# A change to a kernel

A Trainium2 kernel in raw Bass. Each change is traced through the code before it is run; then its result is given, and at the end why.

## The inputs

From the reference program:

~~~python
kernel_name = 'mk_recurrent_d2_jaxref_r8_8e7c6c'
~~~

The reference program's inputs, by name, type and shape:

~~~text
L0_attn_x: float32 [1, 2048, 128]
L0_attn_Wq: float32 [128, 128]
L0_attn_bq: float32 [128]
L0_attn_Wk: float32 [128, 128]
L0_attn_bk: float32 [128]
L0_attn_Wv: float32 [128, 128]
L0_attn_bv: float32 [128]
L0_ffn_Wqkv: float32 [384, 128]
L0_ffn_bqkv: float32 [384]
L0_ffn_Wo: float32 [128, 128]
L0_ffn_bo: float32 [128]
L0_ffn_g1: float32 [128]
L0_ffn_be1: float32 [128]
L0_ffn_g2: float32 [128]
L0_ffn_be2: float32 [128]
L0_ffn_Wg: float32 [8, 128]
L0_ffn_W1: float32 [8, 128, 512]
L0_ffn_b1: float32 [8, 512]
L0_ffn_W2: float32 [8, 512, 128]
L0_ffn_b2: float32 [8, 128]
L1_attn_W_qkv: float32 [128, 384]
L1_attn_W_out: float32 [128, 128]
L1_ffn_g1: float32 [128]
L1_ffn_g2: float32 [128]
L1_ffn_Wq: float32 [128, 128]
L1_ffn_Wkc: float32 [32, 128]
L1_ffn_Wvc: float32 [32, 128]
L1_ffn_Wo: float32 [128, 128]
L1_ffn_Wr: float32 [8, 128]
L1_ffn_expert_bias: float32 [8]
L1_ffn_sW1: float32 [128, 128]
L1_ffn_sW2: float32 [128, 128]
L1_ffn_sW3: float32 [128, 128]
L1_ffn_eW1: float32 [8, 128, 128]
L1_ffn_eW2: float32 [8, 128, 128]
L1_ffn_eW3: float32 [8, 128, 128]
~~~

## The kernel

This version passes the check below. Parts that the changes do not touch are left out, as marked.

~~~python
from contextlib import ExitStack
import concourse.bass as bass
from concourse import mybir
P = 128
T = 2048
NT = T // P
D = 128
F32 = mybir.dt.float32
F32R = mybir.dt.float32r
BF16 = mybir.dt.bfloat16
I32 = mybir.dt.int32
U32 = mybir.dt.uint32
# ... lines 13 to 16 left out
F0 = 512
FC0 = F0 // P
GROUP = 4
WINDOWS = -(-(NT + E0 - 1) // GROUP) * GROUP
GROUPS = WINDOWS // GROUP
# ... lines 22 to 66 left out
    def take(self, *shape):
        words = 1
        for d in shape:
            words *= d
        assert self.at + words <= self.size, (self.at, words, self.size)
        a = self.tensor[:, self.at:self.at + words]
        self.at += words
        names = "abcd"[:len(shape)]
        if len(shape) == 1:
            return a
        return a.rearrange(f"p ({' '.join(names)}) -> p {' '.join(names)}", **dict(zip(names, shape)))
class Link:
    def __init__(self, engine, sem):
        self.engine, self.sem, self.n = engine, sem, 0
# ... lines 81 to 94 left out
def over_tiles(engine, tile, ahead):
    tile(0, 0, first=True, more=ahead < NT)
    tile(1, 1)
    with engine.Fori(1, NT // 2 - 1) as j:
        for parity in range(2):
            tile(j * 2 + parity, parity)
    tile(NT - 2, 0, more=ahead < 2)
    tile(NT - 1, 1, more=False)
# ... lines 103 to 121 left out
def bass_recurrent_two_layers(nc, A, out):
    with ExitStack() as ctx:
        def sb(name, shape, dt=F32):
            return ctx.enter_context(nc.sbuf_tensor(name, shape, dt))
        def sem(name):
            return ctx.enter_context(nc.semaphore(name))
        ps = ctx.enter_context(nc.psum_tensor("ps", [P, 8, 512], F32))
# ... lines 129 to 131 left out
        region = Region(sb("region", [P, REGION]), REGION)
# ... lines 133 to 146 left out
        b1_col = sb("b1_col", [P, E0, FC0])
        w1 = region.take(E0, F0)
        w2 = region.take(E0, FC0, D)
        b2_row = region.take(E0, D)
        ident = sb("ident", [P, P])
        ones = sb("ones", [P, P])
        before = sb("before", [P, P])
        causal = sb("causal", [P, P])
        zeros = sb("zeros", [P, D])
        amask = sb("amask", [P, CS])
        mask4 = sb("mask4", [P, HG])
        ident_b = sb("ident_b", [P, P], BF16)
        amask_b = sb("amask_b", [P, CS], BF16)
        head_blocks = sb("head_blocks", [P, D])
        pair_ones = sb("pair_ones", [P, VZ])
        stats = sb("stats", [P, NT, 6])
        mv = sb("mv", [P, NT, 2])
        vare = sb("vare", [P, NT])
        mhalf = sb("mhalf", [P, NT])
        rstd = sb("rstd", [P, NT])
        lg = sb("lg", [P, NT, E0])
        best = sb("best", [P, NT])
        down_e = sb("down_e", [P, NT, E0])
        onehot = sb("onehot", [P, E0, NT])
        rank = sb("rank", [P, E0, NT])
        upto = sb("upto", [P, E0, NT])
        scanmask = sb("scanmask", [P, E0, NT])
        cnt_i = sb("cnt_i", [P, E0], I32)
        pad = sb("pad", [P, E0])
        end = sb("end", [P, E0])
        base = sb("base", [P, E0])
        slot_f = sb("slot_f", [P, NT])
        slot = sb("slot", [P, NT], U32)
        wstart = sb("wstart", [P, WINDOWS, E0])
        wcmp = sb("wcmp", [P, WINDOWS, E0])
        wexp_f = sb("wexp_f", [P, WINDOWS])
        wexp = sb("wexp", [P, WINDOWS], I32)
        xg = region.take(GROUP, D)
        overlay = region.at
        prob = region.take(2, T)
        probT = region.take(2, 512)
        rmax = sb("rmax", [P, NT])
        nmax = sb("nmax", [P, NT])
        rsum = sb("rsum", [P, NT])
# ... lines 191 to 197 stand in the diff
        yT = xn[:, :, :].rearrange("p t d -> p (t d)")
        wl1 = sb("wl1", [P, 3 * D + D + (D + 2 * DM) + D + E1])
        wq1, wk1, wv1, wout1, wmq, wmo, wr = (wl1[:, a:b] for a, b in cuts([D, D, D, D, D + 2 * DM, D, E1]))
        e13 = sb("e13", [P, ES, 2 * D])
        e2 = sb("e2", [P, ES, D])
        rg1_col = sb("rg1_col", [P, 1])
        rows1 = sb("rows1", [P, D + E1])
        rg2_row, eb_row = (rows1[:, a:b] for a, b in cuts([D, E1]))
        msq = sb("msq", [P, NT])
        rstdq = sb("rstdq", [P, NT])
        shift = sb("shift", [P, NT])
        each_group = [slice(TG * g, TG * (g + 1)) for g in range(NG)]
        region.reset()
        sm = region.take(2, H1, CS)
        p1T = region.take(H1 // 2, P)
        q1T = region.take(T)
        qk = region.take(2, 512)
        region.reset(8192)
        vz = region.take(2, 4 * GC, VZ)
        k4 = region.take(2, GC, HG, CS)
        xsum = region.take(NC)
        xcum = region.take(NC)
        cums = region.take(2, NC)
        mx1 = region.take(2, H1)
        rden = region.take(2 * P)
        kraw = region.take(512)
        region.reset(16384)
        qkv = region.take(NT, D + 2 * DM)
        ka = region.take(NT, M_ROWS)
        crossT = region.take(T)
        qtile2 = region.take(2, HM, M_ROWS)
        o1T = y[:, :, :].rearrange("p t d -> p (t d)")
        region.reset()
        om = region.take(NT, D)
        sp = region.take(SUM_RING, HM * P)
        mxp = region.take(HM, MU // HM)
        negm = region.take(HM)
        oT = region.take(HM * P)
        ol = region.take(HM, DM)
        rsm = region.take(HM)
        region.reset(6144)
        pm = region.take(HELD, 2 * HM * P)
        qmr = sb("qmr", [P, 4, HM * P], F32R)
        qm, qr = qmr[:, 0:2, :], qmr[:, 2:4, :]
        kr = sb("kr", [P, T], F32R)
        ehl = sb("ehl", [P, 2 * ES, 2 * D], F32R)
        xh, xl = kr, qmr
        eh = [ehl[:, e, :] for e in range(ES)]
        el = [ehl[:, ES + e, :] for e in range(ES)]
        region.reset(NT * D)
        lg1 = region.take(NT, E1)
        rw = region.take(NT, E1)
        top1 = region.take(NT, 8)
        topi1 = region.take(NT, 8).bitcast(U32)
        mrow = region.take(NT)
        w12 = region.take(2, NT)
        ix12 = region.take(2, NT)
        iota1 = region.take(NT, E1)
        comb = region.take(NT, ES)
        ctmp = region.take(NT, E1)
        sg = region.take(2, CH)
        h1T = region.take(2, CH)
        s_x = [sem(f"s_x{g}") for g in range(NG)]
        s_w0 = sem("s_w0"); s_rows0 = sem("s_rows0"); s_wexp = sem("s_wexp")
        s_const = sem("s_const"); s_zero = sem("s_zero"); s_zeroed = sem("s_zeroed")
        dve_step = sem("dve_step"); pool_step = sem("pool_step"); act_step = sem("act_step")
        var_ready = [sem(f"var{n}_ready") for n in range(5)]
        rstd_ready = [sem(f"rstd{n}_ready") for n in range(5)]
        xn_ready = sem("xn_ready")
        d_filled = sem("d_filled"); d_drained = sem("d_drained")
        a_filled = sem("a_filled"); a_drained = sem("a_drained")
        y0_ready = sem("y0_ready"); yn_ready = sem("yn_ready")
        y_ready = sem("y_ready"); onehot_ready = sem("onehot_ready")
# ... lines 271 to 277 stand in the diff
        s_w1 = sem("s_w1")
        zn_ready = sem("zn_ready"); z_ready = sem("z_ready"); g_ready = sem("g_ready"); x1_ready = sem("x1_ready")
        xsum_ready = sem("xsum_ready"); mask_ready = sem("mask_ready"); zeros_ready = sem("zeros_ready")
        k0_filled = sem("k0_filled"); k4_ready = sem("k4_ready"); f_filled = sem("f_filled"); f_drained = sem("f_drained")
        s_done = sem("s_done"); half_done = sem("half_done"); s_read = sem("s_read"); mx1_ready = sem("mx1_ready")
        p_ready = sem("p_ready"); p_turned = sem("p_turned"); pT_ready = sem("pT_ready"); pv_done = sem("pv_done")
        rden_ready = sem("rden_ready"); n_ready = sem("n_ready"); high_ready = sem("high_ready"); ka_ready = sem("ka_ready")
        qk_ready = sem("qk_ready"); cv_ready = sem("cv_ready"); o1_ready = sem("o1_ready")
        nx_ready = sem("nx_ready"); wmq_ready = sem("wmq_ready"); rstdq_ready = sem("rstdq_ready"); q_high_ready = sem("q_high_ready"); q_low_ready = sem("q_low_ready")
        mx_filled = sem("mx_filled"); mx_read = sem("mx_read"); m_turned = sem("m_turned")
        tile_ready = sem("tile_ready"); q_turned = sem("q_turned"); qm_ready = sem("qm_ready")
        sum_step = sem("sum_step"); sum_ready = sem("sum_ready"); last_sum_ready = sem("last_sum_ready"); oT_ready = sem("oT_ready"); o_turned = sem("o_turned")
        mr_ready = sem("mr_ready"); st_filled = sem("st_filled"); p_whole = sem("p_whole"); round_done = sem("round_done")
        om_read = sem("om_read"); m_step = sem("m_step")
        eh_ready = sem("eh_ready"); el_ready = sem("el_ready"); xh_ready = sem("xh_ready"); xl_ready = sem("xl_ready")
        rx_ready = sem("rx_ready"); rexp_ready = sem("rexp_ready");
        h13_filled = sem("h13_filled"); sg_ready = sem("sg_ready"); h1T_ready = sem("h1T_ready"); e_filled = sem("e_filled")
        e_read = sem("e_read"); acc_ready = sem("acc_ready"); g1_ready = sem("g1_ready"); prod_ready = sem("prod_ready")
        def window_experts(engine, i):
            _, e = nc.values_load_multi_w_load_instructions(
                wexp[0:1, bass.ds(i * GROUP, GROUP)], engines=(engine,), min_val=0, max_val=E0 - 1,
                skip_runtime_bounds_check_because="wexp is a count of experts, and taken to at most E0 - 1")
            return e
        small = NT // 2
        scores_of = lambda i: ps[:, 4 + (2 * (i % 2) if i < small else 0):8, :].rearrange("p b c -> p (b c)")[:, 0:(i + 1) * P]
        prob_flat = prob.rearrange("p a b -> p (a b)")
        prob_of = lambda i: prob_flat[:, i % 4 * (T // 2):][:, 0:(i + 1) * P] if i < small else prob[:, i % 2, 0:(i + 1) * P]
        def bank(n):
            return ps[:, n, :]
        small = NT // 2
        early_order = [("mha", 0), ("mha", 1), ("mha", 2), ("norm", 0), ("mha", 3), ("project", 0), ("norm", 1), ("norm", 2), ("norm", 3)]
        early_order += [("turn_y", g) for g in range(NG)]
        early_order += [("scores", 0), ("scores", 1), ("logits", 0), ("values", 0), ("scores", 2), ("values", 1), ("ranks", 0)]
        for i in range(2, EARLY):
            if i + 1 < EARLY:
                early_order.append(("scores", i + 1))
            early_order.append(("values", i))
        after = {EARLY + 1: [("added", 0), ("added", 1)],
                 EARLY + 2: [("added", 2), ("added", 3), ("scaled", 0), ("scaled", 1)],
                 EARLY + 3: [("inputs", 0), ("inputs", 1), ("scaled", 2), ("scaled", 3)],
                 EARLY + 4: [("inputs", 2), ("inputs", 3), ("gate", 0), ("gate", 1), ("gate", 2), ("gate", 3)],
                 EARLY + 5: [("gated", 0), ("gated", 1), ("gated", 2), ("xn1", 0), ("xn1", 1), ("xn1", 2)],
                 EARLY + 6: [("gated", 3), ("xn1", 3)]}
        late_order = [("scores", EARLY)]
# ... lines 322 to 342 left out
        for i in range(NT + 2):
            more = beside.get(i, [])
            if i < NT:
                chunk_order.append(("chunk_scores", i))
            chunk_order += more[0:1]
# ... lines 348 to 353 left out
            chunk_order += more[1:2]
# ... lines 355 to 360 left out
            chunk_order += more[2:]
# ... lines 362 to 376 left out
        def _(sp):
# ... lines 378 to 386 left out
            sp.dma_start(w1[:, :, :], A["w1"]).then_inc(s_wexp, 16)
            sp.dma_start(b1_col[:, :, :], A["b1"]).then_inc(s_wexp, 16)
            sp.dma_start(w2[:, :, :, :], A["w2"]).then_inc(s_wexp, 16)
            sp.dma_start(b2_row[:, :, :], A["b2"].partition_broadcast(P)).then_inc(s_wexp, 16)
# ... lines 391 to 398 left out
            sp.dma_start(xg[:, :, :], rin[:, 0:GROUP, :]).then_inc(xg_loaded, 16)
            with sp.Fori(1, GROUPS) as i:
                sp.wait_ge(xg_turned, i)
                sp.dma_start(xg[:, :, :], rin[:, bass.ds(i * GROUP, GROUP), :]).then_inc(xg_loaded, 16)
                sp.wait_ge(og_ready, i * GROUP)
                sp.dma_start(rout[:, bass.ds((i - 1) * GROUP, GROUP), :], og[:, :, :]).then_inc(og_stored, 16)
            sp.wait_ge(og_ready, GROUPS * GROUP)
            sp.dma_start(rout[:, (GROUPS - 1) * GROUP:GROUPS * GROUP, :], og[:, :, :]).then_inc(og_stored, 16)
            sp.wait_ge(og_stored, 16 * GROUPS)
# ... lines 408 to 414 left out
        def _(pool):
            link = Link(pool, pool_step)
            pool.memset(zeros[:, :], 0.0).then_inc(s_zero, 1)
            link.mark(pool.memset(ident[:, :], 0.0))
# ... lines 419 to 422 left out
            link.mark(pool.affine_select(out=ident[:, :], in_=ident[:, :], compare_op=ALU.not_equal, fill=1.0,
# ... lines 424 to 435 left out
            def inverse_deviation(n, g, eps):
                r = each_group[g]
                pool.wait_ge(var_ready[n], TG * (g + 1))
                link(pool.tensor_scalar(vare[:, r], mv[:, r, 1], eps, None, ALU.add))
# ... lines 440 to 445 left out
            def inverse_root(n, g, eps):
# ... lines 447 to 449 left out
                link(pool.tensor_tensor(msq[:, r], msq[:, r], mv[:, r, 1], ALU.add))
                link(pool.tensor_scalar(vare[:, r], msq[:, r], eps, None, ALU.add))
# ... lines 452 to 455 left out
            for g, r in enumerate(each_group):
                pool.wait_ge(xn_ready, TG * (g + 1))
                pool.tensor_tensor(y[:, r, :], xn[:, r, :], rows(bo_row, TG), ALU.add).then_inc(y0_ready, 1)
# ... lines 459 to 468 left out
            link.mark(pool.tensor_copy(ident_b[:, :], ident[:, :]))
# ... lines 470 to 493 left out
            pool.wait_ge(og_stored, 16 * GROUPS)
# ... lines 495 to 508 left out
            link(pool.tensor_scalar(msq[:, :], msq[:, :], 1e-6, None, ALU.add))
# ... lines 510 to 540 left out
            def cross_added(g):
                pool.wait_ge(cv_ready, g + 1)
                pool.wait_ge(n_ready, 2 * g + 2)
                pool.tensor_tensor(o1T[:, tokens(g)], o1T[:, tokens(g)], crossT[:, tokens(g)], ALU.add).then_inc(o1_ready, 1)
# ... lines 545 to 548 left out
            def whole_sum(i, p, first):
# ... lines 550 to 555 left out
                ins = pool.tensor_tensor(o, held(tiles[0]), held(tiles[1]), ALU.add)
                if len(tiles) == 3:
# ... lines 558 to 560 left out
                    ins = pool.tensor_tensor(o, o, held(tiles[2]), ALU.add)
                ins.then_inc(sum_ready, 1)
            cross_added(NG - 1)
            def shared_tile(i, parity, first=False, more=True):
# ... lines 565 to 574 left out
        def _(dve):
# ... lines 576 to 606 left out
            def residual(g):
# ... lines 608 to 610 left out
                dve.tensor_tensor(y[:, each_group[g], :], bank(k % 2).rearrange("p (t d) -> p t d", t=TG),
                                  y[:, each_group[g], :], ALU.add).then_inc(d_drained, 1)
                dve.wait_ge(d_drained, k + 1)
                variances(1, g, y)
            def norm(g):
# ... lines 616 to 618 left out
                dve.tensor_tensor(y[:, r, :], y[:, r, :], rows(be1_row, TG), ALU.add).then_inc(y_ready, TG)
# ... lines 620 to 631 left out
            def places(_):
# ... lines 633 to 636 left out
                fl = lambda a: a[:, :, :].rearrange("p e t -> p (e t)")
                link(dve.tensor_tensor_scan(fl(upto), fl(scanmask), bank(k % 2)[:, NT * E0:2 * NT * E0], 0.0, ALU.mult, ALU.add))
                link(dve.tensor_tensor(rank[:, :, :], upto[:, :, :], of_tile, ALU.subtract))
                link(dve.tensor_tensor(rank[:, :, :], rank[:, :, :], in_tile, ALU.add))
                dve.sem_inc(d_drained, 1)
                link(dve.tensor_scalar(cnt_i[:, :], upto[:, :, NT - 1], float(P - 1), None, ALU.add))
                sh = P.bit_length() - 1
                link(dve.tensor_scalar(cnt_i[:, :], cnt_i[:, :], sh, sh, ALU.logical_shift_right, ALU.logical_shift_left))
                link(dve.tensor_copy(pad[:, :], cnt_i[:, :]))
                link(dve.tensor_tensor_scan(end[:, :], ones[:, 0:E0], pad[:, :], 0.0, ALU.mult, ALU.add))
                link(dve.tensor_tensor(base[:, :], end[:, :], pad[:, :], ALU.subtract))
                link(dve.tensor_tensor(rank[:, :, :], rank[:, :, :], base[:, :].unsqueeze(2).broadcast_to([P, E0, NT]), ALU.add))
                link(dve.tensor_tensor(rank[:, :, :], rank[:, :, :], onehot[:, :, :], ALU.mult))
                link(dve.tensor_reduce(slot_f[:, :], rank[:, :, :].rearrange("p e t -> p t e"), AX.X, ALU.add))
                dve.tensor_copy(slot[:, :], slot_f[:, :]).then_inc(slot_ready, 1)
                link(dve.tensor_tensor(wcmp[:, :, :], end[:, :].unsqueeze(1).broadcast_to([P, WINDOWS, E0]), wstart[:, :, :], ALU.is_le))
                link(dve.tensor_reduce(wexp_f[:, :], wcmp[:, :, :], AX.X, ALU.add))
                dve.tensor_scalar(wexp[:, :], wexp_f[:, :], float(E0 - 1), None, ALU.min).then_inc(wexp_ready, 1)
            def row_max(i):
                dve.wait_ge(score_done, i + 1)
                s = scores_of(i)
                diag = s[:, P * i:P * (i + 1)]
                link(dve.tensor_tensor(diag, diag, causal[:, :], ALU.add))
                link(dve.tensor_reduce(rmax[:, i:i + 1], s, AX.X, ALU.max))
                dve.tensor_scalar(nmax[:, i:i + 1], rmax[:, i:i + 1], -float(D) ** -0.5, None, ALU.mult).then_inc(nmax_ready, 1)
            def attention_out(i):
                k = attention_fill["values", i]
                dve.wait_ge(prob_ready, i + 1)
                link(dve.reciprocal(rinv[:, i:i + 1], rsum[:, i:i + 1]))
                dve.wait_ge(d_filled, k + 1)
                dve.scalar_tensor_tensor(out=s0[:, i, :], in0=bank(k % 2)[:, 0:D], scalar=rinv[:, i:i + 1], in1=bv_row,
                                         op0=ALU.mult, op1=ALU.add).then_inc(d_drained, 1)
            turned_y = lambda g: drain(attention_fill["turn_y", g], yT[:, 512 * g:512 * (g + 1)])
            steps = dict(scores=row_max, values=attention_out, mha=residual, norm=norm, turn_y=turned_y, logits=router, ranks=places)
            for stage, i in early_order:
                if stage in steps:
                    steps[stage](i)
            dve.wait_ge(s_wexp, 64)
            dve.wait_ge(wexp_ready, 1)
            def rows_turned(i):
                dve.wait_ge(xg_turned, i + 1)
                if not isinstance(i, int) or i > 0:
                    dve.wait_ge(h_done, i * GROUP)
# ... lines 680 to 697 stand in the diff
            with dve.Fori(1, GROUPS - 1) as i:
                mix(i)
            mix(GROUPS - 1, more=False)
            def experts_added(g):
                r = each_group[g]
                dve.wait_ge(gathered[g], 16 * TG)
                link(dve.tensor_tensor(moe[:, r, :], y[:, r, :], moe[:, r, :], ALU.add))
                variances(2, g, moe)
            def gate_inputs(g):
                r = each_group[g]
                dve.wait_ge(zn_ready, TG * (g + 1))
                link(dve.tensor_tensor(moe[:, r, :], moe[:, r, :], rows(g2_row, TG), ALU.mult))
                dve.tensor_tensor(moe[:, r, :], moe[:, r, :], rows(be2_row, TG), ALU.add).then_inc(z_ready, 1)
            def gated(g):
                r = each_group[g]
                dve.wait_ge(g_ready, g + 1)
                dve.wait_ge(d_drained, attention_fill["values", TG * g + TG - 1] + 1)
                link(dve.tensor_tensor(moe[:, r, :], moe[:, r, :], s0[:, r, :], ALU.mult))
                dve.tensor_tensor(x[:, r, :], x[:, r, :], moe[:, r, :], ALU.add).then_inc(x1_ready, 1)
                dve.wait_ge(x1_ready, g + 1)
                variances(3, g, x)
            steps = dict(scores=row_max, values=attention_out, added=experts_added, inputs=gate_inputs, gated=gated)
            for stage, i in late_order:
                if stage in steps:
                    steps[stage](i)
            def drain1(stage, g, dst, src):
                dve.wait_ge(f_filled, fill_of[stage, g] + 1)
                return dve.tensor_copy(dst, src)
            def turned1(g):
                drain1("turn1", g, xnT[:, tokens(g)], bank(1)).then_inc(f_drained, 1)
            def queries1(g):
                drain1("q1", g, q1T[:, tokens(g)], bank(1)).then_inc(f_drained, 1)
            def values1(g):
                if g >= 2:
                    dve.wait_ge(pv_done, TG * (g - 1))
                else:
                    dve.wait_ge(zeros_ready, 1)
                drain1("v1", g, vz[CS:P, g % 2, :, :].rearrange("p n (x h d) -> p n x h d", x=3, h=2)[:, :, 0:3:2, 1, :],
                       bank(1)[CS:P, :].rearrange("p (n e d) -> p n e d", e=2, d=D1)).then_inc(f_drained, 1)
            def high_keys(g):
                r = each_group[g]
                dve.wait_ge(f_drained, drained_by["qkv", 2 * g + 1])
                dve.tensor_copy(ka[:, r, 0:DM].bitcast(F32R), qkv[:, r, D:D + DM]).then_inc(high_ready, 1)
            def keys_turned(g):
                drain1("kaT", g, kr[0:M_ROWS, tokens(g)], bank(1)[0:M_ROWS, :]).then_inc(f_drained, 1)
            def chunk_sums(_):
                dve.wait_ge(f_drained, drained_by["turn1", 3])
                link(dve.tensor_reduce(xsum[:, :], xnT[:, :].rearrange("p (c s) -> p c s", s=CS), AX.X, ALU.add))
                link(dve.tensor_scalar(xsum[:, :], xsum[:, :], 1.0 / CS, None, ALU.mult))
                link(dve.tensor_tensor_scan(xcum[:, :], ones[:, 0:NC], xsum[:, :], 0.0, ALU.mult, ALU.add))
# ... lines 748 to 753 left out
            def cross_weighted(g):
                dve.wait_ge(f_drained, drained_by["cross", g])
                c_ = crossT[:, tokens(g)].rearrange("p (c s) -> p c s", s=CS)
                dve.scalar_tensor_tensor(out=c_, in0=c_, scalar=1.0,
                                         in1=cums[:, 1, GC * g:GC * (g + 1)].unsqueeze(2).broadcast_to([P, GC, CS]),
                                         op0=ALU.add, op1=ALU.mult).then_inc(cv_ready, 1)
# ... lines 760 to 793 left out
            def last_sum(i):
                dve.wait_ge(round_done, i * NR + NR - SUM_RING)
                dve.wait_ge(p_whole, i * PAIRS + PAIRS)
                dve.tensor_tensor(sp[:, (NR - 1) % SUM_RING, :], pm[:, (PAIRS - 1) % HELD, 0:HM * P],
                                  pm[:, (PAIRS - 1) % HELD, HM * P:2 * HM * P], ALU.add).then_inc(last_sum_ready, 1)
            OSTEPS = 3
            def shared_out(i):
# ... lines 801 to 804 left out
                dve.tensor_reduce(ol[:, :, :], parts, AX.X, ALU.add).then_inc(om_read, 1)
# ... lines 806 to 821 left out
            def shared_tile(i, parity, first=False, more=True):
# ... lines 823 to 841 left out
            for g in range(NG + 1):
                if g < NG:
# ... lines 844 to 846 left out
                    dve.tensor_tensor(xn[:, r, :], bank(k % 2).rearrange("p (t d) -> p t d", t=TG), xn[:, r, :],
                                      ALU.add).then_inc(d_drained, 1)
# ... lines 849 to 859 left out
            dve.tensor_tensor(lg1[:, :, :], bank(k % 2)[:, 0:NT * E1].rearrange("p (t e) -> p t e", t=NT),
                              eb_row.unsqueeze(1).broadcast_to([P, NT, E1]), ALU.add).then_inc(d_drained, 1)
# ... lines 862 to 866 left out
            link(dve.tensor_reduce(mrow[:, :], rw[:, :, :], AX.X, ALU.add))
# ... lines 868 to 882 left out
            link(dve.tensor_scalar(w12[:, 0, :], w12[:, 1, :], 1.0, None, ALU.add))
# ... lines 884 to 889 left out
            link(dve.tensor_tensor(comb[:, :, 0:E1], comb[:, :, 0:E1], ctmp[:, :, :], ALU.add))
# ... lines 891 to 896 left out
            def add_expert(j, e):
# ... lines 898 to 900 left out
                for t in range(q_):
# ... lines 902 to 905 left out
                    dve.scalar_tensor_tensor(out=a_, in0=bank(4 + e % 2)[:, t * P:(t + 1) * P], scalar=c_, in1=a_,
                                             op0=ALU.mult, op1=ALU.add).then_inc(e_read, 1)
            def finish(j):
# ... lines 909 to 912 left out
                dve.tensor_tensor(y[:, some, :], y[:, some, :], x[:, some, :], ALU.add).then_inc(fin_ready, 1)
# ... lines 914 to 924 left out
            with dve.Fori(1, NCH) as j:
# ... lines 926 to 928 left out
        def _(act):
# ... lines 930 to 932 left out
            def projected(n):
                for g in range(4):
                    k = A_FILLS["proj"] + 4 * n + g
                    act.wait_ge(a_filled, k + 1)
                    if n < 3:
                        act.activation(dst[n][:, 512 * g:512 * (g + 1)], bank(2 + k % 2), ACT.Identity,
                                       bias=cols0[:, n:n + 1], scale=1.0).then_inc(a_drained, 1)
                    else:
                        act.activation(v[:, 4 * g:4 * g + 4, :].rearrange("p t d -> p (t d)"), bank(2 + k % 2),
                                       ACT.Copy).then_inc(a_drained, 1)
            def normalise(n, g, src, dst, ready):
                act.wait_ge(rstd_ready[n], g + 1)
                for t in range(TG * g, TG * (g + 1)):
                    act.activation(dst[:, t, :], src[:, t, :], ACT.Identity, bias=shift[:, t:t + 1],
                                   scale=rstd[:, t:t + 1]).then_inc(ready, 1)
            projected(0)
            projected(1)
            normalise(1, 0, y, y, yn_ready)
            normalise(1, 1, y, y, yn_ready)
            projected(2)
            normalise(1, 2, y, y, yn_ready)
            normalise(1, 3, y, y, yn_ready)
            projected(3)
            def exponents(i):
                act.wait_ge(nmax_ready, i + 1)
                if i >= small:
                    act.wait_ge(d_filled, attention_fill["values", i - 2] + 1)
                elif i >= 4:
                    act.wait_ge(d_filled, attention_fill["values", i - 4] + 1)
                act.activation(prob_of(i), scores_of(i), ACT.Exp, bias=nmax[:, i:i + 1], scale=float(D) ** -0.5,
                               accum_out=rsum[:, i:i + 1]).then_inc(prob_ready, 1)
            turn = [A_FILLS["turn"]]
            def turned(i, blocks):
                for b in blocks:
                    k = turn[0]
                    n = min(4, i + 1 - b) * P
                    act.wait_ge(a_filled, k + 1)
                    act.activation(probT[:, k % 2, 0:n], bank(2 + k % 2)[:, 0:n], ACT.Copy).then_inc(a_drained, 1)
                    turn[0] += 1
            waiting = []
            def score(i):
                waiting.append(i)
                if i < 2 or i == EARLY:
                    exponents(waiting.pop())
            def value(i):
                blocks = range(0, i + 1, 4)
                turned(i, blocks[:2])
                while waiting:
                    exponents(waiting.pop(0))
                turned(i, blocks[2:])
            steps = dict(scores=score, values=value)
# ... lines 984 to 994 stand in the diff
                act.activation(moe[:, r, :], moe[:, r, :], ACT.Silu).then_inc(g_ready, 1)
            steps = dict(scores=score, values=value, gate=gate,
                         scaled=lambda g: normalise(2, g, moe, moe, zn_ready),
                         xn1=lambda g: normalise(3, g, x, xn, xn_ready))
            for stage, i in late_order:
                if stage in steps:
                    steps[stage](i)
            def keys1(g):
                if g == 0:
                    act.wait_ge(mask_ready, 1)
                    act.wait_ge(k0_filled, 1)
                    for h in range(HG):
                        ins = act.activation(k4[:, 0, :, h, :], bank(2).rearrange("p (c s) -> p c s", s=CS), ACT.Copy,
                                             scale=mask4[:, h:h + 1])
                    ins.then_inc(k4_ready, 1)
                    return
                act.wait_ge(f_filled, fill_of["k1", g] + 1)
                if g >= 2:
                    act.wait_ge(k4_ready, g)
                act.activation(kraw[:, :], bank(1), ACT.Copy).then_inc(f_drained, 1)
            def values1(g):
                act.wait_ge(f_filled, fill_of["v1", g] + 1)
                if g >= 2:
                    act.wait_ge(pv_done, TG * (g - 1))
                else:
                    act.wait_ge(zeros_ready, 1)
                act.activation(vz[0:CS, g % 2, :, :].rearrange("p n (x h d) -> p n x h d", x=3, h=2)[:, :, 0:3:2, 0, :],
                               bank(1)[0:CS, :].rearrange("p (n e d) -> p n e d", e=2, d=D1), ACT.Copy).then_inc(f_drained, 1)
            def projected1(u):
                W3 = D + 2 * DM
                act.wait_ge(rstdq_ready, 1)
                act.wait_ge(f_filled, fill_of["qkv", u] + 1)
                for n in range(2):
                    ins = act.activation(qkv[:, 2 * u + n, :], bank(1)[:, W3 * n:W3 * (n + 1)], ACT.Copy,
                                         scale=rstdq[:, 2 * u + n:2 * u + n + 1])
                ins.then_inc(f_drained, 1)
            def expert_halves(n):
                for e in range(3 * n, 3 * n + 3):
                    act.activation(eh[e], e13[:, e, :], ACT.Copy).then_inc(eh_ready, 1)
            def cross(g):
                act.wait_ge(f_filled, fill_of["cross", g] + 1)
                act.activation(crossT[:, tokens(g)], bank(1), ACT.Tanh, scale=0.5 * SC1).then_inc(f_drained, 1)
            def chunk_exponents(i):
                act.wait_ge(s_read, i + 1)
                act.activation(sm[:, i % 2, :, :], sm[:, i % 2, :, :], ACT.Exp, scale=SC1).then_inc(p_ready, 1)
            def chunk_turned(i):
# ... lines 1041 to 1043 left out
                act.activation(p1T[:, :, :], ps[:, 2:4, :].rearrange("p b (n c) -> p (b n) c", c=P), ACT.Copy).then_inc(pT_ready, 1)
                if i + 1 < NT:
                    chunk_exponents(i + 1)
            def queries(i, parity, first=False):
# ... lines 1048 to 1050 left out
                act.activation(qm[0:R_ROWS, parity, :], bank(7)[0:R_ROWS, :], ACT.Copy).then_inc(qm_ready, 1)
            def maxima(i, parity):
                act.wait_ge(m_turned, i + 1)
                act.activation(qr[0:M_ROWS, parity, :], bank(7)[0:M_ROWS, :], ACT.Copy).then_inc(mr_ready, 1)
# ... lines 1055 to 1069 left out
            def sums(i):
# ... lines 1071 to 1073 left out
                act.activation(oT[:, :], bank(6), ACT.Copy).then_inc(oT_ready, 1)
            def query_tile(i, parity, first=False):
# ... lines 1076 to 1078 left out
                act.activation(qtile2[:, parity, :, 0:DM].bitcast(F32R), q, ACT.Copy).then_inc(q_high_ready, 1)
                act.activation(qtile2[:, parity, :, DM:2 * DM].bitcast(F32R), q, ACT.Copy).then_inc(tile_ready, 1)
            def first_queries(i):
                act.wait_ge(f_filled, fill_of["query", i] + 1)
                act.activation(qm[0:R_ROWS, i, :], bank(1)[0:R_ROWS, :], ACT.Copy).then_inc(f_drained, 1)
# ... lines 1084 to 1093 left out
            def shared_tile(i, parity, first=False, more=True):
                if still(i, 2):
                    query_tile(i + 2, parity)
                for k in range(PAIRS):
# ... lines 1098 to 1102 left out
                    if k == TURN_SLOT // 2 and more:
# ... lines 1104 to 1106 left out
            for g in range(4):
                k = A_FILLS["s1"] + g
                act.wait_ge(a_filled, k + 1)
                act.activation(s0[:, 4 * g:4 * g + 4, :].rearrange("p t d -> p (t d)"), bank(2 + k % 2), ACT.Copy).then_inc(a_drained, 1)
            for j in range(NCH):
                act.wait_ge(d_drained, D_FILLS["nx2T"] + j + 1)
                act.activation(xh[:, CH * j:CH * (j + 1)], xnT[:, CH * j:CH * (j + 1)], ACT.Copy).then_inc(xh_ready, 1)
# ... lines 1114 to 1131 left out
            with act.Fori(1, NCH) as j:
# ... lines 1133 to 1135 left out
        def _(pe):
# ... lines 1137 to 1145 left out
            def turn(k0, src, ready):
                for g in range(4):
                    o = d_fill(k0 + g)
                    for t in range(4 * g, 4 * g + 4):
                        if ready is not None:
                            pe.wait_ge(ready, t + 1)
                        ins = pe.transpose(o[:, P * (t % 4):P * (t % 4 + 1)], src[:, t, :], ident[:, :])
# ... lines 1153 to 1174 left out
            def turn_y(g):
                o = d_fill(attention_fill["turn_y", g])
                pe.wait_ge(y_ready, TG * (g + 1))
                for t in range(4 * g, 4 * g + 4):
                    ins = pe.transpose(o[:, P * (t % 4):P * (t % 4 + 1)], y[:, t, :], ident[:, :])
# ... lines 1180 to 1200 left out
                    pe.wait_ge(prob_ready, i - 1)
                for c in range(0, n, 512):
                    m = min(512, n - c)
                    ins = pe.matmul(scores_of(i)[:, c:c + m], qT[:, P * i:P * (i + 1)], kT[:, c:c + m], start=True, stop=True)
                ins.then_inc(score_done, 1)
            def turn_probs(i, b):
                k = turns[0]
                o = a_fill(k)
                if b == 0:
                    pe.wait_ge(prob_ready, i + 1)
                for j in range(b, min(b + 4, i + 1)):
                    ins = pe.transpose(o[:, P * (j - b):P * (j - b + 1)], prob_of(i)[:, P * j:P * (j + 1)], ident[:, :])
                ins.then_inc(a_filled, 1)
                turns[0] += 1
                return k
            def weigh(i, b, k, o):
                pe.wait_ge(a_drained, k + 1)
                for j in range(b, min(b + 4, i + 1)):
                    ins = pe.matmul(o[:, 0:D], probT[:, k % 2, P * (j - b):P * (j - b + 1)], v[:, j, :],
                                    start=(j == 0), stop=(j == i))
                if b + 4 > i:
                    ins.then_inc(d_filled, 1)
            def values(i):
                o = d_fill(attention_fill["values", i])
                last = None
                for b in range(0, i + 1, 4):
                    k = turn_probs(i, b)
                    if last is not None:
                        weigh(i, *last, o)
                    last = (b, k)
                weigh(i, *last, o)
            steps = dict(scores=scores, values=values, mha=mha, project=project, turn_y=turn_y, logits=logits, ranks=ranks)
            for stage, i in early_order:
                if stage in steps:
                    steps[stage](i)
            pe.wait_ge(wexp_ready, 1)
            pe.wait_ge(s_wexp, 64)
            pe.wait_ge(d_drained, attention_fill["values", EARLY - 1] + 1)
            pe.wait_ge(prob_ready, EARLY)
            def turn_window_rows(i):
                pe.wait_ge(xg_loaded, i * 16 + 16)
                if not isinstance(i, int) or i > 0:
                    pe.wait_ge(xgT_ready, i)
# ... lines 1244 to 1278 stand in the diff
                mix(i)
            mix(GROUPS - 1, more=False)
            pe.wait_ge(og_ready, GROUPS * GROUP)
            for stage, i in late_order:
                if stage in steps:
                    steps[stage](i)
            pe.wait_ge(s_w1, 80)
            pe.wait_ge(d_drained, D_FILLS["attention"] + len(attention_fill))
            pe.wait_ge(a_drained, A_FILLS["turn"] + sum(i // 4 + 1 for i in range(NT)))
            pe.wait_ge(prob_ready, NT)
            pe.wait_ge(mask_ready, 1)
            def fill(stage, g):
                pe.wait_ge(f_drained, drained_before[stage, g])
                return bank(1)
            def turn_next(g):
                o = fill("turn1", g)
                for t in range(TG):
                    pe.wait_ge(xn_ready, NT + TG * g + t + 1)
                    ins = pe.transpose(o[:, P * t:P * (t + 1)], xn[:, TG * g + t, :], ident[:, :])
                ins.then_inc(f_filled, 1)
            def keys1(g):
                if g == 0:
                    pe.wait_ge(f_drained, drained_by["turn1", 0])
                    pe.matmul(bank(2), wk1, xnT[:, tokens(0)], start=True, stop=True).then_inc(k0_filled, 1)
                    return
                pe.matmul(fill("k1", g), wk1, xnT[:, tokens(g)], start=True, stop=True).then_inc(f_filled, 1)
            def queries1(g):
                pe.matmul(fill("q1", g), wq1, xnT[:, tokens(g)], start=True, stop=True).then_inc(f_filled, 1)
            def values1(g):
                o = fill("v1", g)
                heads = wv1.rearrange("p (m h d) -> p m h d", h=2, d=D1)
                for c in range(GC):
                    for h in range(2):
                        ins = pe.matmul(o[CS * h:CS * (h + 1), CS * c:CS * (c + 1)], xnT[:, CS * (GC * g + c):CS * (GC * g + c + 1)],
                                        heads[:, :, h, :], start=True, stop=True)
                ins.then_inc(f_filled, 1)
            def project1(u):
                W3 = D + 2 * DM
                o = fill("qkv", u)
                pe.wait_ge(wmq_ready, 1)
                for n in range(2):
                    ins = pe.matmul(o[:, W3 * n:W3 * (n + 1)], xnT[:, P * (2 * u + n):P * (2 * u + n + 1)], wmq, start=True, stop=True)
                ins.then_inc(f_filled, 1)
            def turn_keys(g):
                o = fill("kaT", g)
                pe.wait_ge(ka_ready, 2 * g + 2)
                for t in range(TG):
                    ins = pe.transpose(o[0:M_ROWS, P * t:P * (t + 1)], ka[:, TG * g + t, :], ident[:, :])
# ... lines 1327 to 1358 left out
            def chunk_turn(i):
# ... lines 1360 to 1363 left out
                for n in range(H1 // 2):
                    ins = pe.transpose(ps[:, 2 + n // 4, P * (n % 4):P * (n % 4 + 1)], flat[:, P * n:P * (n + 1)], ident[:, :])
# ... lines 1366 to 1386 left out
            def turn1(k0, src, ready, first):
                for g in range(4):
                    o = d_fill(k0 + g)
                    for t in range(4 * g, 4 * g + 4):
                        if ready is not None:
                            pe.wait_ge(ready, first + t + 1)
                        ins = pe.transpose(o[:, P * (t % 4):P * (t % 4 + 1)], src[:, t, :], ident[:, :])
                    ins.then_inc(d_filled, 1)
            def turn_queries(i, parity, first=False):
# ... lines 1396 to 1399 left out
                for h in range(HM):
                    ins = pe.transpose(bank(7)[0:R_ROWS, P * h:P * (h + 1)], qtile2[:, parity, h, 0:R_ROWS], ident[:, :])
                ins.then_inc(q_turned, 1)
            def turn_maxima(i, parity):
# ... lines 1404 to 1408 left out
                for h in range(HM):
                    ins = pe.transpose(bank(7)[0:M_ROWS, P * h:P * (h + 1)], qtile2[:, parity, h, :], ident[:, :])
# ... lines 1411 to 1444 left out
            def turn_rows(i):
# ... lines 1446 to 1449 left out
                for h in range(HM):
                    ins = pe.transpose(bank(7)[:, h * P:(h + 1) * P], oT[:, h * P:(h + 1) * P], ident[:, :])
                ins.then_inc(o_turned, 1)
            def first_queries(i):
# ... lines 1454 to 1456 left out
                for h in range(HM):
                    ins = pe.transpose(o[0:R_ROWS, P * h:P * (h + 1)], qtile2[:, i, h, 0:R_ROWS], ident[:, :])
# ... lines 1459 to 1476 left out
            def shared_tile(i, parity, first=False, more=True):
                for t in range(NT):
# ... lines 1479 to 1486 left out
                    if t == TURN_SLOT and more:
# ... lines 1488 to 1550 left out
            with pe.Fori(1, NCH) as j:
                mixture(j)
def layouts(np, i):
    c = np.ascontiguousarray
    a = {k: np.asarray(v) for k, v in i.items()}
    D_ = a["L0_attn_Wq"].shape[0]
    return dict(
# ... lines 1558 to 1562 left out
        w1=c(a["L0_ffn_W1"].transpose(1, 0, 2)),
        b1=c(a["L0_ffn_b1"].reshape(8, 4, 128).transpose(2, 0, 1)),
        w2=c(a["L0_ffn_W2"].reshape(8, 4, 128, D_).transpose(2, 0, 1, 3)),
# ... lines 1566 to 1586 left out
~~~

## The check

Each version is built for the chip and then run in the instruction-level simulator with its race detector on. The run must end, and the outputs must be finite and agree with the reference within bounds. A version can fail by a data race, a semaphore race, a deadlock, NaN or inf, wrong values, a read of memory that it has not written, or a refusal by the build. The simulator fills memory that was never written with NaN and refuses most reads of bytes that still belong to an earlier tile.

## Change 1, to the kernel above

~~~diff
--- before.py
+++ after.py
@@ -191,7 +191,7 @@
         rinv = sb("rinv", [P, NT])
         region.reset(overlay)
         xgT = region.take(GROUP, P)
-        hb = region.take(GROUP, F0)
+        w1s = region.take(GROUP, F0)
         hT = region.take(GROUP, F0)
         og = sb("og", [P, GROUP, D])
         moe = vfT[:, :].rearrange("p (t d) -> p t d", t=NT)
@@ -271,7 +271,7 @@
         slot_ready = sem("slot_ready"); scattered = sem("scattered"); wexp_ready = sem("wexp_ready")
         score_done = sem("score_done"); nmax_ready = sem("nmax_ready"); prob_ready = sem("prob_ready")
         xg_loaded = sem("xg_loaded"); xg_turned = sem("xg_turned"); xgT_ready = sem("xgT_ready")
-        h_done = sem("h_done"); hb_ready = sem("hb_ready"); h_turned = sem("h_turned"); hT_ready = sem("hT_ready")
+        h_done = sem("h_done"); even_ready = sem("even_ready"); odd_ready = sem("odd_ready"); w1s_ready = sem("w1s_ready")
         o_done = sem("o_done"); og_ready = sem("og_ready"); og_stored = sem("og_stored")
         gathered = [sem(f"gathered{g}") for g in range(NG)]
         s_out = sem("s_out"); fin_ready = sem("fin_ready")
@@ -680,18 +680,18 @@
                 dve.tensor_copy(xgT[:, :, :], bank(0).rearrange("p (b d) -> p b d", b=GROUP)).then_inc(xgT_ready, 1)
             def mix(i, first=False, more=True):
                 e = window_experts(mybir.EngineType.DVE, i)
-                for b in range(GROUP):
-                    dve.wait_ge(h_turned, i * GROUP + b + 1)
+                for b in (0, 2):
+                    dve.wait_ge(h_done, i * GROUP + b + 1)
                     for c in range(FC0):
-                        ins = dve.tensor_scalar(hT[:, b, c * P:(c + 1) * P], bank(6 + b % 2)[:, c * P:(c + 1) * P],
+                        ins = dve.tensor_scalar(hT[:, b, c * P:(c + 1) * P], bank(2 + b)[:, c * P:(c + 1) * P],
                                                 b1_col[:, e[b], c:c + 1], 0.0, ALU.add, ALU.max)
-                    ins.then_inc(hT_ready, 1)
-                    if b == 1 and more:
-                        rows_turned(i + 1)
+                    ins.then_inc(even_ready, 1)
+                if more:
+                    rows_turned(i + 1)
                 if not first:
                     dve.wait_ge(og_stored, i * 16)
-                dve.wait_ge(o_done, i + 1)
                 for b in range(GROUP):
+                    dve.wait_ge(o_done, i * GROUP + b + 1)
                     dve.tensor_tensor(og[:, b, :], bank(1)[:, b * D:(b + 1) * D], b2_row[:, e[b], :], ALU.add).then_inc(og_ready, 1)
             rows_turned(0)
             mix(0, first=True)
@@ -984,11 +984,28 @@
             for stage, i in early_order:
                 if stage in steps:
                     steps[stage](i)
-            with act.Fori(0, GROUPS) as i:
+            def odd_windows(i, first=False):
+                e = window_experts(mybir.EngineType.Activation, i)
+                if not first:
+                    act.wait_ge(o_done, i * GROUP)
+                for b in (1, 3):
+                    act.wait_ge(h_done, i * GROUP + b + 1)
+                    for c in range(FC0):
+                        ins = act.activation(hT[:, b, c * P:(c + 1) * P], bank(2 + b)[:, c * P:(c + 1) * P], ACT.Relu,
+                                             bias=b1_col[:, e[b], c:c + 1])
+                    ins.then_inc(odd_ready, 1)
+            def weights_copied(i):
+                e = window_experts(mybir.EngineType.Activation, i)
                 for b in range(GROUP):
-                    act.wait_ge(h_done, i * GROUP + b + 1)
-                    act.activation(hb[:, b, :], bank(2 + b), ACT.Copy).then_inc(hb_ready, 1)
-            act.wait_ge(o_done, GROUPS)
+                    act.activation(w1s[:, b, :], w1[:, e[b], :], ACT.Copy).then_inc(w1s_ready, 1)
+            act.wait_ge(s_wexp, 64)
+            act.wait_ge(wexp_ready, 1)
+            weights_copied(0)
+            odd_windows(0, first=True)
+            with act.Fori(1, GROUPS) as i:
+                weights_copied(i)
+                odd_windows(i)
+            act.wait_ge(o_done, GROUPS * GROUP)
             def gate(g):
                 r = each_group[g]
                 act.wait_ge(z_ready, g + 1)
@@ -1244,35 +1261,34 @@
                 for b in range(GROUP):
                     ins = pe.transpose(bank(0)[:, b * D:(b + 1) * D], xg[:, b, :], ident[:, :])
                 ins.then_inc(xg_turned, 1)
-            def turn_hidden(i, b):
-                pe.wait_ge(hb_ready, i * GROUP + b + 1)
-                if b >= 2:
-                    pe.wait_ge(hT_ready, i * GROUP + b - 1)
+            def hidden_turned(i, b):
+                pe.wait_ge(w1s_ready, i * GROUP + b + 1)
                 for c in range(FC0):
-                    ins = pe.transpose(bank(6 + b % 2)[:, c * P:(c + 1) * P], hb[:, b, c * P:(c + 1) * P], ident[:, :])
-                ins.then_inc(h_turned, 1)
+                    ins = pe.matmul(bank(2 + b)[:, c * P:(c + 1) * P], w1s[:, b, c * P:(c + 1) * P], xgT[:, b, :],
+                                    start=True, stop=True)
+                ins.then_inc(h_done, 1)
             def second_products(i, b, e):
-                pe.wait_ge(hT_ready, i * GROUP + b + 1)
+                if b % 2 == 0:
+                    pe.wait_ge(even_ready, i * 2 + b // 2 + 1)
+                else:
+                    pe.wait_ge(odd_ready, i * 2 + b // 2 + 1)
                 for c in range(FC0):
                     ins = pe.matmul(bank(1)[:, b * D:(b + 1) * D], hT[:, b, c * P:(c + 1) * P], w2[:, e[b], c, :],
                                     start=(c == 0), stop=(c == FC0 - 1))
-                return ins
+                ins.then_inc(o_done, 1)
             def mix(i, first=False, more=True):
                 e = window_experts(mybir.EngineType.PE, i)
                 pe.wait_ge(xgT_ready, i + 1)
+                for b in range(3):
+                    hidden_turned(i, b)
                 if not first:
                     pe.wait_ge(og_ready, i * GROUP)
-                for b in range(GROUP):
-                    pe.matmul(bank(2 + b), xgT[:, b, :], w1[:, e[b], :], start=True, stop=True).then_inc(h_done, 1)
-                turn_hidden(i, 0)
-                turn_hidden(i, 1)
+                second_products(i, 0, e)
+                hidden_turned(i, 3)
                 if more:
                     turn_window_rows(i + 1)
-                for b in range(GROUP):
-                    ins = second_products(i, b, e)
-                    if b + 2 < GROUP:
-                        turn_hidden(i, b + 2)
-                ins.then_inc(o_done, 1)
+                for b in range(1, GROUP):
+                    second_products(i, b, e)
             turn_window_rows(0)
             mix(0, first=True)
             with pe.Fori(1, GROUPS - 1) as i:
~~~

### Trace

1. Hunks in order.
 - Region: `hb` becomes `w1s = region.take(GROUP, F0)`, with the same 2048 words at the same place after `xgT`.
 - Semaphores: `hb_ready`, `h_turned` and `hT_ready` go. `even_ready`, `odd_ready` and `w1s_ready` come. `o_done` stays, but its counting changes below.
 - DVE `mix`: ReLU only for b = 0, 2, from banks 2 and 4. `rows_turned(i + 1)` follows both. The `og` loop now waits `o_done` once per b and reads bank 1.
 - ACT: new `odd_windows` (banks 3 and 5 into `hT`) and `weights_copied` (`w1` into `w1s`). The final wait is `GROUPS * GROUP`.
 - PE: `hidden_turned` multiplies `w1s` by `xgT` into banks 2 to 5. `second_products` writes bank 1 and increments `o_done` for each b. The order in `mix` changes.

2. Does the new product give the right layout? `matmul(bank(2+b)[:, cP:(c+1)P], w1s[:, b, cP..], xgT[:, b, :])` yields lhsT.T @ rhs, which is [hidden feature, row]. The former path transposed [row, feature] into the same shape. `b1_col[:, e[b], c:c+1]` is one bias per feature partition. ACT computes func(scale * in + bias), here Relu, equal to DVE's add then max. `hT` then serves as lhsT with `w2[:, e[b], c, :]`. Each output is 128 columns and each bank holds 512 fp32 values, so it fits. The values are right.

3. Is `w1s` overwritten too early? In group 1, `weights_copied(1)` writes slots 0 to 3. Just before it, `odd_windows(0)` waited for `h_done` >= 4 at b = 3, so all sixteen products of group 0 have completed. For middle i the wait was i*4, and the last trip is the same. PE reads slot b only after `w1s_ready >= i*4+b+1`. Closed by `act.wait_ge(h_done, i * GROUP + b + 1)` at b = 3.

4. Does the first `w1s` write land on live `prob`? From `overlay`, `xgT` is words 0 to 511, `w1s` 512 to 2559, and `hT` 2560 to 4607. `prob` is 0 to 4095 and `probT` 4096 to 5119. ACT no longer waits for `h_done` before this write. Its last early step is `value(EARLY - 1)`, whose `turned` waits `a_filled >= k + 1` for every transposed block. Those transposes are the PE reads of `prob`, and MATMULs complete in program order. `w1s` does not reach `probT`. The write is ordered after the reads.
 `hT` slot 3 covers words 4096 to 4607, which is `probT` slot 0. ACT writes it after `h_done >= 4`, which PE reaches only after the early `weigh` products. It closes as well.

5. Are `w1`, `b1_col` and `wexp` ready for ACT? `act.wait_ge(s_wexp, 64)` covers the four DMAs of 16. `act.wait_ge(wexp_ready, 1)` covers the expert numbers. Both precede `weights_copied(0)`.

6. `hT` reuse. Even slots in group 1: DVE's group 0 output loop has waited up to `o_done >= 4`, so PE's reads of every slot are finished. Odd slots: `act.wait_ge(o_done, i * GROUP)` gives 4 at i = 1 and i*4 later. Both close. On the read side, b = 0, 2 wait `even_ready` for 2i+1 and 2i+2, and b = 1, 3 wait `odd_ready` for the same numbers. These agree with two increments per group on each semaphore.

7. Banks 2 to 5 and `xgT`. `hidden_turned(i+1, b)` writes bank 2+b after PE has passed `even_ready >= 2i+2` and `odd_ready >= 2i+2`. Those increments sit on the last reader of each bank, so there is no overlap.
 `rows_turned(i + 1)` waits for `h_done >= (i+1)*4` before rewriting `xgT`, so all four products of group i have read it. Bank 0 is rewritten only after `xgT_ready >= i+1`.

8. Does the new order deadlock? Group 0: PE issues b = 0, 1, 2 and `h_done` reaches 3. DVE does b = 0 and 2, and ACT does b = 1. PE passes `even_ready >= 1`, runs second product 0, then hidden 3, and `h_done` becomes 4. ACT does b = 3. PE turns the rows of group 1, which needs `xg_loaded >= 32`; SP issued that load after `xg_turned >= 1`. DVE copies them, then waits for `o_done` 1 to 4.
 Group 1: PE needs `og_ready >= 4` before its second products, and DVE has supplied it in group 0. SP's trip 2 needs `xg_turned >= 2`, and the `og_ready >= 4` wait of trip 1 is met. In the last group `more=False` drops the next turn on both engines. No cycle is found.

9. Bank 1 is left. Before, all four second product groups ran, then one `o_done` increment came, and DVE waited `o_done, i + 1` before any read. Now the writer does `ins.then_inc(o_done, 1)` after each b. The reader does `dve.wait_ge(o_done, i * GROUP + b + 1)` and then reads `bank(1)[:, b * D:(b + 1) * D]`.
 Group 0, b = 0: DVE may read columns 0 to 127 of bank 1 once `o_done` is 1. PE's second product 1 then writes columns 128 to 255 of the same bank on all 128 partitions. Does any wait hold PE back? Between product 0 and product 1 PE waits for `w1s_ready`, `xg_loaded`, `xgT_ready` and `odd_ready >= 1`. None of these comes from the `og` addition. `og_ready` is waited on only once per group, before b = 0.
 Does any wait hold DVE back? `rows_turned(1)` makes it wait for `xg_turned >= 2` and `h_done >= 4`. Both are incremented before products 1 to 3, so they do not order those products. The same holds for reads b = 1 and 2 against products b+1 to 3; only the read of b = 3 is ordered after every write.

10. Are different columns enough? The Trainium skill's page on PSUM says that a TensorE write and a VectorE read of one bank and one 32-partition quadrant at once raise `PSUM_COLLISION`, disjoint columns included, and that guarding is by bank and quadrant. Both accesses cover all four quadrants of bank 1. The printed code elsewhere respects this: `values1` gives DVE partitions CS:P and ACT 0:CS of bank 1, and fills signal once per whole bank.
 In time the overlap is plausible too. DVE finishes the `xgT` copy while PE runs twelve fp32 matmuls for b = 1 to 3, and DVE starts reading as soon as `o_done` shows b = 0.

11. Could the `start=True` of product 1 spoil product 0? It clears only bits, and group 0's accumulation is already closed, so the data stays. The fault is the unordered bank access, not the sum.

12. Exit: ACT waits `o_done >= GROUPS * GROUP` before late exponents overwrite the overlay, and PE waits `og_ready` for all groups before reusing banks. Both close.

13. Weighing: layout, region reuse, counts and progress hold. The one open place is bank 1, where DVE's reads for b = 0 to 2 and PE's writes for later b have no order, from the first group on. The forecast is a data race by PSUM bank conflict. The remaining doubt is whether the detector flags disjoint columns of one bank.

Verdict before the run: it fails with a data race (chance of passing: 24 in 100).

### Result

The version failed with a data race.

~~~text
PsumBankConflict: PSUM bank conflict (core 0): DVE READ(ps) and the earlier PE WRITE(ps) both use PSUM bank 1, partitions 0-31, and nothing orders them: the earlier instruction is PE instruction #235 and engine DVE is only synchronized with PE instructions through #227.
Prior Instruction I-4559 :  PE Matmult out=[dt.float32@ps_set+768:[[4096, 128], [1, 128]]] in=[dt.float32@region_set:R[PE_tmp_4557][[24576, 128], [1, 128]], dt.float32@region_set+21888:[[24576, 128], [1, 128]]] start_tensor_calc=False stop_tensor_calc=True tile_size=(128, 128) tile_position=(0, 0)  update:S[o_done]++1
Current Instruction I-1128 : DVE TensorTensor out=[dt.float32@og_set:[[512, 128], [1, 128]]] in=[dt.float32@ps_set+512:[[4096, 128], [1, 128]], dt.float32@region_set:R[DVE_tmp_1135][[24576, 128], [1, 128]]] op=AluOpType.add  update:S[og_ready]++1
~~~

## Trying a fix

Step 9 found this: PE #235 writes `ps_set+768`, slot 2 of bank 1, and DVE, synchronized only through #227, reads slot 0 at `ps_set+512`. A repair must put all four `o_done` increments before the first read; one wait hoisted above DVE's loop supplies that.

~~~diff
--- before.py
+++ after.py
@@ -691,6 +691,6 @@
                 if not first:
                     dve.wait_ge(og_stored, i * 16)
+                dve.wait_ge(o_done, i * GROUP + GROUP)
                 for b in range(GROUP):
-                    dve.wait_ge(o_done, i * GROUP + b + 1)
                     dve.tensor_tensor(og[:, b, :], bank(1)[:, b * D:(b + 1) * D], b2_row[:, e[b], :], ALU.add).then_inc(og_ready, 1)
             rows_turned(0)
~~~

All four products of a group now precede the first `og` addition, and `og_ready >= i * GROUP` already holds the next group's writes back. Products 1 to 3 need only `even_ready` and `odd_ready`, never an addition of their own group, so no cycle appears. ACT's counts of `o_done` stay right, and no space is added. The remaining risk is a second fault hidden by the first, in `w1s` or the overlay; steps 3 to 7 leave little room for one. Chance of passing: 88 in 100.

The patched version passed the check.

The run confirms that waiting for all four products removes the reported conflict without a deadlock; it was not run on a chip. The wait cures the fault, and gives up the overlap of early additions with later products. The claim that products 1 to 3 "need only `even_ready` and `odd_ready`" is too narrow: PE also passes `w1s_ready`, `xg_loaded` and `xgT_ready` before them. None depends on their own group's additions. The sentence that a repair "must put all four `o_done` increments before the first read" is too strict: holding each later product back until the pending addition has read bank 1 would order the accesses as well.

## Why change 1 failed

The Trainium skill's PSUM page decides the case: two engines must not access one bank and quadrant at once, even at disjoint columns. Before the change, a single `o_done` increment after all four products, awaited before DVE's first read, protected bank 1. On a chip an actual overlap raises `PSUM_COLLISION`, and the read mostly returns wrong data (not run).

The trace in hindsight. Step 9 decided it, by finding no wait that orders DVE's early reads and PE's later products. Step 10 supplied the bank and quadrant rule.

Recounted: three remaining b at four matmuls give the twelve of step 10. The step 4 ranges 512 to 2559, 2560 to 4607 and 4096 to 5119 add up.

The message settles the doubt left in step 13: the detector does flag disjoint columns of one bank. The pass of the patched version agrees with steps 3 to 8, which found the reuse, the counts and the progress in order. The remark in step 10 that `values1` keeps the engines apart rests on `CS`, whose value is left out.

To carry over. When one completion signal for a PSUM bank is split into several so that a reader can start earlier, check that every remaining write to that bank and quadrant is either finished before the read starts or held back until the read is done, because disjoint columns do not separate TensorE writes from VectorE reads.
